# A change to a kernel

A Trainium2 kernel in raw Bass. Each change is traced through the code before it is run; then its result is given, and at the end why.

## The inputs

The reference program's inputs, by name, type and shape:

~~~text
x: float32 [8, 128, 128]
ctx_768: float32 [8, 77, 96]
g_xattn: float32 [2]
g_ffn: float32 [2]
L0_xattn_Wq: float32 [128, 1024]
L0_xattn_Wk: float32 [96, 1024]
L0_xattn_Wv: float32 [96, 1024]
L0_xattn_Wout: float32 [1024, 128]
L0_xattn_bout: float32 [128]
L0_ffn_Wr: float32 [128, 8]
L0_ffn_W1: float32 [8, 128, 512]
L0_ffn_W3: float32 [8, 128, 512]
L0_ffn_W2: float32 [8, 512, 128]
L1_xattn_Wq: float32 [128, 1024]
L1_xattn_Wk: float32 [96, 1024]
L1_xattn_Wv: float32 [96, 1024]
L1_xattn_Wo: float32 [1024, 128]
L1_xattn_bo: float32 [128]
L1_ffn_w_router: float32 [128, 8]
L1_ffn_w_gating: float32 [128, 8]
L1_ffn_w_gate: float32 [8, 128, 512]
L1_ffn_w_up: float32 [8, 128, 512]
L1_ffn_w_down: float32 [8, 512, 128]
~~~

## The kernel

This version passes the check below. Parts that the changes do not touch are left out, as marked.

~~~python
from contextlib import ExitStack
import numpy as np
import concourse.bass as bass
from concourse import mybir
F32 = mybir.dt.float32
F32R = mybir.dt.float32r
BF16 = mybir.dt.bfloat16
U32 = mybir.dt.uint32
ALU = mybir.AluOpType
ACT = mybir.ActivationFunctionType
AX = mybir.AxisListType
P = 128
D = 128
C = 96
B, S, M = 8, 128, 77
T = B * S
TT = T // P
KEYS = B * M
KT = -(-KEYS // P)
KLAST = KEYS - (KT - 1) * P
H0, DH0 = 8, 128
H1, DH1 = 16, 64
E, F = 8, 512
FT = F // P
TOPK = 2
CAP = max(1, -(-T * TOPK * 5 // (4 * E)))
SLOTS = E * CAP
EPS = 1e-5
BANK = 512
SCALE0 = 1.5 * DH0 ** -0.5
SCALE1 = DH1 ** -0.5
def f32(ap):
    return ap.bitcast(F32)
class Split:
    def __init__(self, hi, lo):
        self.hi, self.lo = hi, lo
    def __getitem__(self, at):
        return Split(self.hi[at], self.lo[at])
    def view(self, pattern, **sizes):
        return Split(self.hi.rearrange(pattern, **sizes), self.lo.rearrange(pattern, **sizes))
def matmul3(pe, out, lhsT, rhs, start=True, stop=True):
    pe.matmul(out, lhsT.hi, rhs.hi, start=start, stop=False)
    pe.matmul(out, lhsT.hi, rhs.lo, start=False, stop=False)
    return pe.matmul(out, lhsT.lo, rhs.hi, start=False, stop=stop)
class Core:
# ... lines 46 to 49 left out
    def sb(self, name, shape, dt=F32):
        return self.stack.enter_context(self.nc.sbuf_tensor("sb_" + name, shape, dt))
# ... lines 52 to 59 left out
def keep_busy(pe, g, bank, n):
    for _ in range(n):
        pe.matmul(g.psum[:, bank, :], g.warm[:, 0:P], g.warm[:], start=True, stop=True)
# ... lines 63 to 91 left out
def layernorm_apply(dve, x, moments, rstd, xn, done):
    for t in range(TT):
        dve.tensor_scalar(xn[:, t, :], x[:, t, :], moments[:, t, 0:1], rstd[:, t:t + 1],
                          ALU.subtract, ALU.mult).then_inc(done, 1)
def prepare0(core, g, io):
    nc = core.nc
    with ExitStack() as stack:
# ... lines 99 to 118 left out
        pe_done, hi_done, lo_done = c.sem("a_pe"), c.sem("a_hi"), c.sem("a_lo")
# ... lines 120 to 124 left out
        JOBS = V0 + KT
        WARM = {WQ: 14, QK: 8, KEY[0]: 4}
        def slot(j):
            return g.psum[:, 2 * (j % 4):2 * (j % 4) + 2, :].rearrange("p b n -> p (b n)")
        def evacuation(j):
# ... lines 130 to 142 left out
            if j < V0:
                half = ps.rearrange("p (b n) -> p b n", b=2)[:, :, 0:KEYS // 2]
                return half, g.keys0[:, KEY.index(j), :].view("p (b n) -> p b n", b=2), 1.0
# ... lines 146 to 165 left out
        def _(act):
# ... lines 167 to 171 left out
            for j in range(JOBS):
                if j == KEY[0]:
                    act.wait_ge(loaded["wout"], 16)
                    act.copy(wout_s.hi, wout[:]).then_inc(wout_hi, 1)
                ps, to, factor = evacuation(j)
                act.wait_ge(pe_done, j + 1)
                act.activation(to.hi, ps, ACT.Copy, scale=factor).then_inc(hi_done, 1)
            act.wait_ge(loaded["small"], 64)
            act.activation(g.gates[:], gates_raw[:], ACT.Tanh).then_inc(hi_done, 1)
        @block.gpsimd
        def _(pool):
# ... lines 183 to 192 left out
            for t in range(TT):
                pool.tensor_scalar(xn[:, t, :], g.x[:, t, :], moments[:, t, 0:1], rstd[:, t:t + 1],
                                   ALU.subtract, ALU.mult).then_inc(xn_done, 1)
        @block.vector
        def _(dve):
            step = Chain(dve, g.dve_steps)
            dve.memset(warm[:], 0.0).then_inc(warm_done, 1)
            for j in range(JOBS):
# ... lines 201 to 204 left out
                if j == KEY[0]:
                    dve.wait_ge(wout_hi, 1)
                    dve.tensor_tensor(wout_s.lo, wout[:], f32(wout_s.hi), ALU.subtract).then_inc(wout_lo, 1)
                ps, to, factor = evacuation(j)
                dve.wait_ge(hi_done, j + 1)
                if factor == 1.0:
                    dve.tensor_tensor(to.lo, ps, f32(to.hi), ALU.subtract).then_inc(lo_done, 1)
                else:
                    dve.scalar_tensor_tensor(out=to.lo, in0=ps, scalar=factor, in1=f32(to.hi),
                                             op0=ALU.mult, op1=ALU.subtract).then_inc(lo_done, 1)
        @block.tensor
        def _(pe):
            pe.wait_ge(warm_done, 1)
            for j in range(JOBS):
                ps = slot(j)
                wait(pe, lo_done, j - 3)
# ... lines 221 to 236 left out
                elif j == QK:
                    pe.wait_ge(lo_done, WK + 1)
                    for h in range(H0):
                        last = matmul3(pe, ps[0:C, h * D:(h + 1) * D], wkT[:, h, :], wqT[:, h, :])
                elif j == VO:
                    pe.wait_ge(lo_done, WV + 1)
# ... lines 243 to 249 left out
                elif j < V0:
                    pe.wait_ge(lo_done, QK + 1)
# ... lines 252 to 256 left out
                else:
                    pe.wait_ge(lo_done, VO + 1)
# ... lines 259 to 284 left out
def route_normalise(eng, g, t):
    r = g.route
    eng.wait_ge(r.rstd_done, t // PAIR + 1)
    eng.tensor_scalar(r.xn[:, t, :], g.x[:, t, :], g.moments[:, t, 0:1], r.rstd[:, t:t + 1],
                      ALU.subtract, ALU.mult).then_inc(r.xn_done, 1)
def route_turn(pe, g, p):
    r = g.route
    pe.wait_ge(r.xn_done, PAIR * (p + 1))
    for i in range(PAIR):
        last = pe.transpose(r.turned_ps[:, i * P:(i + 1) * P], r.xn[:, p * PAIR + i, :], g.ident[:])
    last.then_inc(r.turned, 1)
def route_copy(act, g, p):
    r = g.route
    act.wait_ge(r.turned, p + 1)
    act.copy(r.xnT[:], r.turned_ps).then_inc(r.turned_out, 1)
# ... lines 300 to 394 left out
def alloc_routing(core, g):
# ... lines 396 to 402 left out
    r.earlier, r.ones = core.sb("earlier", [P, P], BF16), core.sb("ones_bf", [P, P], BF16)
# ... lines 404 to 410 left out
        core.sb(n, [P, TOPK, TT]) for n in ("pos", "over", "slot_base", "where_to"))
    r.scatter_at = core.sb("scatter_at", [P, TOPK, TT], U32)
    (r.wr_loaded, r.const_done, r.biased, r.x_done, r.var_done, r.rstd_done, r.xn_done, r.turned, r.turned_out,
     r.logits_done, r.clipped, r.best_done, r.expert_done, r.chosen_done, r.read_done, r.counted_done, r.seen_done, r.pos_done, r.placed, r.at_done, r.scattered) = (
        core.sem("r_" + n) for n in (
            "wr", "const", "biased", "x", "var", "rstd", "xn", "turned", "turnedout", "logits", "clipped", "best", "expert",
# ... lines 417 to 419 left out
    bank = g.psum[:, 7, :]
    r.back_ps, r.turned_ps = bank[:, 0:PAIR * D], bank[:, PAIR * D:PAIR * D + PAIR * P]
    r.logits_ps = bank[:, 0:PAIR * E].rearrange("p (t e) -> p t e", e=E)
    def pos_ps(p):
        at = g.psum[:, 0, :] if p == TT // PAIR - 2 else bank
        return at[:, PAIR * E:2 * PAIR * E].rearrange("p (t e) -> p t e", e=E)
    r.pos_ps = pos_ps
def attention0(core, g, io):
    nc = core.nc
    with ExitStack() as stack:
# ... lines 430 to 438 left out
        turned, hi_done, lo_done = c.sem("b_turned"), c.sem("b_hi"), c.sem("b_lo")
        pv_done, out_done, back_done = (c.sem("b_" + n) for n in ("pv", "out", "back"))
# ... lines 441 to 444 left out
        half = KEYS // 2
        def scores(u):
            return g.psum[:, 2 * (u % 2):2 * (u % 2) + 2, 0:half]
        def turned_bank(i):
            return g.psum[:, 4 + i, :]
        out_ps = g.psum[:, 6, 0:2 * P]
# ... lines 451 to 464 left out
        def _(sp):
            sp.dma_start(r.wr[:], io["L0_ffn_Wr"]).then_inc(r.wr_loaded, 16)
            sp.dma_start(g.wo1[:], io["L1_xattn_Wo"].rearrange("(t p) d -> p t d", p=P)).then_inc(g.wo1_loaded, 16)
            for j, name in enumerate(("L1_xattn_Wq", "L1_xattn_Wk", "L1_xattn_Wv")):
# ... lines 469 to 532 left out
        def _(pe):
# ... lines 534 to 541 left out
            def step(turn, s):
                if exists(turn, s):
                    q = g.xnT[:, (turn * 2 + s % 2) * P:(turn * 2 + s % 2 + 1) * P]
                    wait(pe, exp_done, unit(turn, s - 1))
                    for b in range(2):
                        last = matmul3(pe, scores(s)[:, b, :], q,
                                       g.keys0[:, s // 2, b * half:(b + 1) * half])
                    last.then_inc(scores_done, 1)
                if exists(turn, s - 2):
# ... lines 551 to 554 left out
                    for i, (a, b) in enumerate(CHUNKS):
                        wait(pe, lo_done, unit(turn, u - 1) * 2 + i + 1)
# ... lines 557 to 559 left out
                        last.then_inc(turned, 1)
# ... lines 561 to 566 left out
                if s % 2 == 0 and exists(turn, s - 4):
                    pe.wait_ge(lo_done, unit(turn, s - 3) * 2 + 1)
# ... lines 569 to 571 left out
                if s % 2 == 1 and exists(turn, s - 5):
                    pe.wait_ge(lo_done, unit(turn, s - 4) * 2 + 2)
# ... lines 574 to 589 left out
            keep_busy(pe, g, 2, 10)
        @block.scalar
        def _(act):
            def step(turn, s):
                if s == 4 and exists(turn, s - 5):
                    act.wait_ge(pv_done, turn * H0)
                    act.copy(outT[:], out_ps).then_inc(out_done, 1)
                if exists(turn, s - 2):
# ... lines 598 to 600 left out
                    for i, (a, b) in enumerate(CHUNKS):
                        act.wait_ge(turned, unit(turn, u) * 2 + i + 1)
                        act.copy(weightsT[(u // 2) % 2].hi[:, a:b, u % 2, :],
                                 turned_bank(i)[:, 0:(b - a) * P].rearrange("p (k q) -> p k q", q=P)).then_inc(hi_done, 1)
                if exists(turn, s):
                    act.wait_ge(max_done, unit(turn, s + 1))
                    wait(act, turned, unit(turn, s - 3) * 2)
# ... lines 608 to 615 left out
        def _(dve):
            own = Own(dve, g.dve_steps)
            def step(turn, s):
# ... lines 619 to 623 left out
                if exists(turn, s - 2):
                    u = s - 2
                    for i, (a, b) in enumerate(CHUNKS):
                        dve.wait_ge(hi_done, unit(turn, u) * 2 + i + 1)
                        dve.tensor_tensor(weightsT[(u // 2) % 2].lo[:, a:b, u % 2, :],
                                          turned_bank(i)[:, 0:(b - a) * P].rearrange("p (k q) -> p k q", q=P),
                                          f32(weightsT[(u // 2) % 2].hi[:, a:b, u % 2, :]),
                                          ALU.subtract).then_inc(lo_done, 1)
# ... lines 632 to 681 left out
def load_expert(sp, io, names, e, raw, loaded, which=(0, 1, 2)):
# ... lines 683 to 702 left out
VALUE_JOBS = 2 * KT
EARLY_VALUES = 4
# ... lines 705 to 714 left out
def value_product(pe, g, n, ps):
    kt, odd = n // 2, n % 2
    for i in range(2):
        first = odd * (H1 // 2) + 4 * i
# ... lines 719 to 721 left out
def value_copy(act, g, n, ps):
    if n >= VALUE_RING:
        act.wait_ge(g.values_stored[n % VALUE_RING], values_stored_by(n - VALUE_RING))
    return act.copy(g.staged_values[n % VALUE_RING][0:value_rows(n)].rearrange("p h d -> p (h d)"),
                    ps[0:value_rows(n)].rearrange("p b n -> p (b n)"))
def store_values(sp, g, n):
    for b, k, rows, at in value_segments(n):
        sp.dma_start(g.values1[b].rearrange("(h o k) d -> o k h d", o=2, k=M)[n % 2, k:k + rows],
                     g.staged_values[n % VALUE_RING][at:at + rows]).then_inc(g.values_stored[n % VALUE_RING], 16)
def wait_values(sp, g, b):
    end = ((b + 1) * M - 1) // P * 2 + 2
    for n in range(max(0, end - VALUE_RING), end):
        sp.wait_ge(g.values_stored[n % VALUE_RING], values_stored_by(n))
def dispatch(core, g, io):
    nc = core.nc
    with ExitStack() as stack:
        c = core.scope(stack)
        wo = g.wo1
        wqT, wkT = c.split("wq1T", [P, H1 // 2, D]), c.split("wk1T", [P, H1 // 2, C])
        wvT, wo_s = c.split("wv1T", [P, H1 // 2, C]), c.split("wo1s", [P, H1 // 2, D])
# ... lines 742 to 746 left out
        pe_done, hi_done, lo_done = c.sem("c_pe"), c.sem("c_hi"), c.sem("c_lo")
        WV, WQ, WK, VO, VO_B, QK, QK_B = range(7)
        VALUES = 7
        JOBS = VALUES + EARLY_VALUES
        RAW = {WQ: (0, D), WK: (1, C), WV: (2, C)}
        RING = 3
        def slot(j):
            return g.psum[:, 2 * (j % RING):2 * (j % RING) + 2, :]
# ... lines 755 to 770 left out
        def _(sp):
# ... lines 772 to 778 left out
            for n in range(2):
                sp.wait_ge(hi_done, VALUES + n + 1)
                store_values(sp, g, n)
# ... lines 782 to 790 left out
        def _(act):
            def evacuate(j):
                act.wait_ge(pe_done, j + 1)
                if is_value(j):
                    value_copy(act, g, j - VALUES, slot(j)).then_inc(hi_done, 1)
                    return
                ps, to, factor = evacuation(j)
                act.activation(to.hi, ps, ACT.Copy, scale=factor).then_inc(hi_done, 1)
            act.wait_ge(g.wo1_loaded, 16)
            act.copy(wo_s.hi, wo[:]).then_inc(wo_hi, 1)
# ... lines 801 to 807 left out
            for j in range(VALUES, JOBS):
                evacuate(j)
        @block.vector
        def _(dve):
            step, own = Chain(dve, g.dve_steps), Own(dve, g.dve_steps)
            def evacuate(j):
                ps, to, factor = evacuation(j)
                dve.wait_ge(hi_done, j + 1)
                if factor == 1.0:
                    dve.tensor_tensor(to.lo, ps, f32(to.hi), ALU.subtract).then_inc(lo_done, 1)
                else:
                    for o in range(2):
                        last = dve.scalar_tensor_tensor(out=to.lo[:, o], in0=ps[:, o], scalar=factor,
                                                        in1=f32(to.hi[:, o]), op0=ALU.mult, op1=ALU.subtract)
                    last.then_inc(lo_done, 1)
# ... lines 823 to 829 left out
            dve.tensor_tensor(wo_s.lo, wo[:], f32(wo_s.hi), ALU.subtract).then_inc(wo_lo, 1)
# ... lines 831 to 842 left out
            dve.tensor_tensor(lead[:], r.top[:, :, 1], r.top[:, :, 0], ALU.subtract).then_inc(lead_done, 1)
# ... lines 844 to 856 left out
        def _(pe):
            def free(j):
                if is_value(j - RING):
                    pe.wait_ge(hi_done, j - RING + 1)
                elif j >= RING:
                    pe.wait_ge(lo_done, j - RING + 1)
            def turn_weights(j):
# ... lines 864 to 867 left out
                for i in range(H1 // 2):
# ... lines 869 to 872 left out
            def fold(j, lhs, rhs, part):
                free(j)
                for i in range(H1 // 4):
                    for odd in range(2):
                        at, pair = slice(odd * DH1, (odd + 1) * DH1), part * (H1 // 4) + i
# ... lines 878 to 882 left out
            keep_busy(pe, g, SPARE, 6)
            route_turn(pe, g, last_pair)
            keep_busy(pe, g, SPARE, 2)
            route_logits(pe, g, last_pair)
            turn_weights(WK)
            pe.wait_ge(lo_done, WV + 1)
            pe.wait_ge(wo_lo, 1)
            fold(VO, wvT, wo_s, 0)
            keep_busy(pe, g, SPARE, 1)
            route_count(pe, g, last_pair)
            keep_busy(pe, g, SPARE, 4)
            fold(VO_B, wvT, wo_s, 1)
            keep_busy(pe, g, SPARE, 6)
            pe.wait_ge(lo_done, WK + 1)
            fold(QK, wkT, wqT, 0)
            fold(QK_B, wkT, wqT, 1)
            pe.wait_ge(lo_done, VO_B + 1)
            for j in range(VALUES, JOBS):
                free(j)
                value_product(pe, g, j - VALUES, slot(j)).then_inc(pe_done, 1)
def experts0(core, g, io):
    nc = core.nc
    with ExitStack() as stack:
# ... lines 906 to 911 left out
        hid = [c.split(f"ehid{i}", [P, FT, CAP]) for i in range(2)]
# ... lines 913 to 918 left out
        turned, turned_hi, turned_lo = c.sem("d_turned"), c.sem("d_turnedhi"), c.sem("d_turnedlo")
# ... lines 920 to 931 left out
        def up_bank(f, which):
            return g.psum[:, 2 * (f % 2) + which, 0:CAP]
        def down_ps(i):
            return g.psum[:, 5 + i % 2, 0:CAP]
        turned_ps = g.psum[:, 4, 0:CAP]
        back_ps = g.psum[:, 7, 0:NT * D].rearrange("p (s d) -> p s d", d=D)
# ... lines 938 to 941 left out
        def _(sp):
            def load(e):
# ... lines 944 to 946 left out
                sp.wait_ge(turned, e - 1)
# ... lines 948 to 950 left out
            for e in range(2, E):
                if e < EARLY_VALUES:
                    store_values(sp, g, e)
                load(e)
        @block.gpsimd
        def _(pool):
            def low(i, n):
                i = i % 2
                return pool.tensor_tensor(parts[i][n].lo, raw[i][n][:], f32(parts[i][n].hi), ALU.subtract)
            def up_low(turn, i, n):
                e = turn * 2 + i
                wait(pool, up_done, (e - 1) * FT)
# ... lines 963 to 976 left out
        def _(act):
            def split_weight(turn, i, n):
# ... lines 979 to 981 left out
                if n == 0:
                    wait(act, up_done, (e - 1) * FT)
                if n == 2:
                    wait(act, down_done, e - 1)
                act.copy(parts[i % 2][n].hi, raw[i % 2][n][:]).then_inc(down_w_hi if n == 2 else up_w_hi, 1)
            def tokens_hi(turn, i):
                act.wait_ge(turned, turn * 2 + i + 1)
                act.copy(tokensT[i % 2].hi, turned_ps).then_inc(turned_hi, 1)
            def hidden_high(turn, i, f):
# ... lines 991 to 995 left out
                act.wait_ge(mult_done, e * FT + f + 1)
                act.copy(hid[i % 2].hi[:, f, :], hidden[f % 2][:]).then_inc(hid_hi, 1)
# ... lines 998 to 1002 left out
            def step(turn, i, ahead=True):
                e = turn * 2 + i
                for f in range(FT):
                    n = e * FT + f
                    if f == 0:
                        hidden_high(turn, i - 1, FT - 1)
# ... lines 1009 to 1013 left out
                    if f == 0:
                        split_weight(turn, i, 2)
                    else:
                        hidden_high(turn, i, f - 1)
                    if f == 1 and ahead:
                        split_weight(turn, i + 1, 1)
                    if f == 1 and ahead:
                        tokens_hi(turn, i + 1)
                    if f == 3:
                        store(turn, i - 2)
            for n in range(2):
                split_weight(0, 0, n)
            tokens_hi(0, 0)
            turns(step, act)
            hidden_high(E // 2, -1, FT - 1)
            for i in range(2):
                store(E // 2, i - 2)
        @block.vector
        def _(dve):
            def tokens_lo(turn, i):
                dve.wait_ge(turned_hi, turn * 2 + i + 1)
                dve.tensor_tensor(tokensT[i % 2].lo, turned_ps, f32(tokensT[i % 2].hi),
                                  ALU.subtract).then_inc(turned_lo, 1)
            def copy_down(turn, i):
                if before(turn, i):
                    return
                dve.wait_ge(down_done, turn * 2 + i + 1)
                dve.tensor_copy(down_out[:], down_ps(i)).then_inc(down_copied, 1)
            def copy_result(turn, i):
                if before(turn, i):
                    return
                e = turn * 2 + i
                dve.wait_ge(back_done, e + 1)
                wait(dve, stored[i % 2], CREDIT + (turn + (i // 2)) * 32)
                dve.tensor_copy(result[i % 2][0:FIRST, 0, :], back_ps[0:FIRST, 0, :])
                dve.tensor_copy(result[i % 2][0:LIKE, 1:NT, :], back_ps[0:LIKE, 1:NT, :]).then_inc(result_done, 1)
            def hidden_low(turn, i, f):
                if before(turn, i):
                    return
                dve.wait_ge(hid_hi, (turn * 2 + i) * FT + f + 1)
                dve.tensor_tensor(hid[i % 2].lo[:, f, :], hidden[f % 2][:], f32(hid[i % 2].hi[:, f, :]),
                                  ALU.subtract).then_inc(hid_lo, 1)
            def step(turn, i, ahead=True):
                e = turn * 2 + i
                for f in range(FT):
                    n = e * FT + f
                    if f == 0:
                        copy_down(turn, i - 2)
                        hidden_low(turn, i - 1, FT - 1)
                    if f == 2:
                        copy_result(turn, i - 2)
                    dve.wait_ge(silu_done, n + 1)
                    wait(dve, hid_lo, n - 1)
                    dve.tensor_tensor(hidden[f % 2][:], silu[f % 2][:], up_bank(f, 1), ALU.mult).then_inc(mult_done, 1)
                    if f == 2 and ahead:
                        tokens_lo(turn, i + 1)
                    if f > 0:
                        hidden_low(turn, i, f - 1)
            for i in range(2):
                dve.sem_inc(stored[i], CREDIT)
            dve.sem_inc(down_copied, 1)
            dve.wait_ge(w_loaded[0], 32)
            dve.wait_ge(up_w_hi, 2)
# ... lines 1077 to 1086 stand in the diff
                e = turn * 2 + i
                pe.wait_ge(r_loaded[i % 2], (turn + i // 2) * 32 + 32)
                wait(pe, turned_lo, e)
                wait(pe, up_done, (e - 1) * FT)
                for s, (a, b) in enumerate(TILES):
                    last = pe.transpose(turned_ps[:, a:b], rows[i % 2][0:b - a, s, :], g.ident[0:b - a, 0:b - a])
                last.then_inc(turned, 1)
            def down(turn, i, f):
                if before(turn, i):
                    return
                e = turn * 2 + i
                if f == 0:
                    pe.wait_ge(down_w_lo, e + 1)
                    wait(pe, down_copied, e)
                pe.wait_ge(hid_lo, e * FT + f + 1)
                last = matmul3(pe, down_ps(i), parts[i % 2][2][:, f * D:(f + 1) * D], hid[i % 2][:, f, :],
                               start=f == 0, stop=f == FT - 1)
                if f == FT - 1:
                    last.then_inc(down_done, 1)
            def back(turn, i):
                if before(turn, i):
                    return
                e = turn * 2 + i
                pe.wait_ge(down_copied, e + 2)
                wait(pe, result_done, e + 1)
                for s, (a, b) in enumerate(TILES):
                    last = pe.transpose(back_ps[0:b - a, s, :], down_out[:, a:b], g.ident[:])
                last.then_inc(back_done, 1)
            def step(turn, i, ahead=True):
                e = turn * 2 + i
                pe.wait_ge(up_w_lo, e * 2 + 2)
                pe.wait_ge(turned_lo, e + 1)
                for f in range(FT):
                    n = e * FT + f
                    wait(pe, mult_done, n - 1)
                    for which in range(2):
                        last = matmul3(pe, up_bank(f, which), parts[i][which][:, f * P:(f + 1) * P], tokensT[i])
                    last.then_inc(up_done, 1)
                    down(turn, i - 1, f)
                    if f == 0 and ahead:
                        transposes(turn, i + 1)
                    if f == 1:
                        back(turn, i - 2)
            pe.sem_inc(result_done, 1)
            transposes(0, 0)
# ... lines 1132 to 1140 stand in the diff
        c = core.scope(stack)
        gathered = c.sb("gathered", [P, TT, TOPK, D])
        xn = g.route.xn
        stats, moments = g.stats, g.moments
        var_eps, rstd = c.sb("ln_var2", [P, TT]), c.sb("ln_rstd2", [P, TT])
        gated_bias = c.sb("gated_bias", [P, D])
        HT = TT // 2
        got = [c.sem(f"v_gathered{t}") for t in range(TT)]
# ... lines 1149 to 1155 stand in the diff
        half_keys = KEYS // 2
        def key_slot(h):
            return g.psum[:, 2 * (h % RING):2 * (h % RING) + 2, :]
        value_slot = g.psum[:, 6:8, :]
        def keys(h):
# ... lines 1161 to 1167 stand in the diff
        @block.gpsimd
        def _(pool):
            def power(d):
                at = slice(d * HT, (d + 1) * HT)
                pool.wait_ge(var_done, d + 1)
                pool.tensor_tensor(rstd[:, at], var_eps[:, at], g.minus_half[:, at], ALU.pow).then_inc(rstd_done, 1)
            for i in range(2):
                pool.memset(g.raw_values[i][:, NT1 - 1, :], 0.0).then_inc(pad_done, 1)
            for i in range(2):
                pool.wait_ge(g.experts_stored[i], CREDIT + 32 * (E // 2))
            for t in range(TT):
                for k in range(TOPK):
                    pool.indirect_dma_start(
# ... lines 1181 to 1189 stand in the diff
                pool.tensor_tensor(g.x[:, t, :], g.x[:, t, :], gated_bias[:], ALU.add)
# ... lines 1191 to 1215 stand in the diff
            def keys_low(first, last):
                for h in range(first, last):
                    ps, to = keys(h)
                    dve.wait_ge(hi_done, KEY[h] + 1)
                    dve.tensor_tensor(to.lo, ps, f32(to.hi), ALU.subtract).then_inc(lo_done, 1)
            def variance(d):
                at = slice(d * HT, (d + 1) * HT)
                dve.tensor_scalar(var_eps[:, at], moments[:, at, 1], EPS, None, ALU.add).then_inc(var_done, 1)
            def normalise(d):
                dve.wait_ge(rstd_done, d + 1)
# ... lines 1226 to 1233 stand in the diff
                for k in range(TOPK):
                    step(dve.scalar_tensor_tensor(out=g.x[:, t, :], in0=gathered[:, t, k, :],
                                                  scalar=g.token_weights[:, k, t:t + 1], in1=g.x[:, t, :],
                                                  op0=ALU.mult, op1=ALU.add))
                step(dve.bn_stats(stats[:, t, :], g.x[:, t, :]))
                last = dve.bn_aggr(moments[:, t, :], stats[:, t, :])
# ... lines 1240 to 1251 stand in the diff
                for t in range(d * HT, (d + 1) * HT):
                    pe.wait_ge(xn_done, t + 1)
# ... lines 1254 to 1259 stand in the diff
                        pe.wait_ge(hi_done, VALUE[n - 1] + 1)
                    last = value_product(pe, g, EARLY_VALUES + n, value_slot)
                else:
                    h = KEY.index(j)
                    wait(pe, lo_done, h - RING + 1)
                    for b in range(2):
# ... lines 1266 to 1277 stand in the diff
def load_values(sp, g, b, i):
    rows = g.values1.rearrange("b n d -> (b n) d")[bass.ds(b * N1, N1), :]
    sp.dma_start(g.raw_values[i][:, 0:NT1 - 1, :],
                 rows[0:(NT1 - 1) * P, :].rearrange("(t p) d -> p t d", p=P)).then_inc(g.values_loaded[i], 16)
    sp.dma_start(g.raw_values[i][0:LAST1, NT1 - 1, :], rows[(NT1 - 1) * P:N1, :]).then_inc(g.values_loaded[i], 16)
def attention1(core, g, io):
    nc = core.nc
    with ExitStack() as stack:
        c = core.scope(stack)
        NT, LAST = NT1, LAST1
        CHUNKS = [(0, 4), (4, 8), (8, NT)]
        xnT, raw_values, values_loaded = g.xn1T, g.raw_values, g.values_loaded
        pad_done = c.sem("e_pad")
        one = NT * 2 * D
        values = [g.folds[:, i * one:(i + 1) * one].rearrange("p (t w d) -> p t w d", w=2, d=D) for i in range(2)]
        PAIRED = 12
        neg_max = c.sb("neg_max1", [P, H1])
        den, rden = c.sb("den1", [P, H1]), c.sb("rden1", [P, H1])
        weights = [c.sb(f"weights1_{i}", [P, NT * P]) for i in range(2)]
        by_head = [w[:, 0:N1].rearrange("p (h k) -> p h k", k=M) for w in weights]
        weightsT = Split(*(g.folds[:, 2 * one + i * NT * P:2 * one + (i + 1) * NT * P] for i in range(2)))
        v_hi, v_lo = c.sem("e_vhi"), c.sem("e_vlo")
        scores_done, max_done, sub_done, exp_done = (c.sem("e_" + n) for n in ("scores", "max", "sub", "exp"))
        biased_done = c.sem("e_biased")
        den_done, rden_done, norm_done = c.sem("e_den"), c.sem("e_rden"), c.sem("e_norm")
        turned, hi_done, lo_done = c.sem("e_turned"), c.sem("e_hi"), c.sem("e_lo")
        pv_done, x_part, x_done = c.sem("e_pv"), c.sem("e_xpart"), c.sem("e_x")
        HALF = PAIRED // 2
        GROUPS = [(0, 0, HALF), (1, HALF, PAIRED), (2, PAIRED, H1)]
        NC = len(CHUNKS)
        paired_ps = g.psum[:, 0:2, 0:HALF * M].rearrange("p b (h k) -> p b h k", k=M)
        other_ps = g.psum[:, 2, 0:(H1 - PAIRED) * M].rearrange("p (h k) -> p h k", k=M)
        def paired(by):
            return by[:, 0:PAIRED].rearrange("p (b h) -> p b h", b=2)
        def shifted(i):
            return by_head[i][:, 0:PAIRED, :].rearrange("p (b h) k -> p b h k", b=2)
        def chunk(p):
            a, z = CHUNKS[p]
            return g.psum[:, 3 + p, 0:(z - a) * P]
        def output(i):
            return g.psum[:, 6 + i, 0:2 * D]
        def value_high(i):
            return values[i][:, :, 0, :]
        def value_low(i):
            return values[i][:, :, 1, :]
        def turns(step, engine):
            for turn in range(B // 2 + 1):
                for i in range(2):
                    step(turn, i, turn < B // 2, turn > 0)
        def middle(turn, i, new):
            return (new or i == 0) and turn + i > 0
        def buffer_before(i):
            return (i - 1) % 2
        block = stack.enter_context(nc.Block())
        @block.sync
        def _(sp):
            def step(turn, i, new, old):
                if new and old:
                    b = turn * 2 + i
# ... lines 1337 to 1342 stand in the diff
        @block.gpsimd
        def _(pool):
            for i in range(2):
                pool.memset(weights[i][:, N1:NT * P], 0.0).then_inc(pad_done, 1)
            def step(turn, i, new, old):
                if not middle(turn, i, new):
                    return
                b = turn * 2 + i - 1
                j = buffer_before(i)
                pool.wait_ge(rden_done, b + 1)
                pool.tensor_tensor(by_head[j], by_head[j], rden[:].unsqueeze(2).to_broadcast([P, H1, M]),
                                   ALU.mult).then_inc(norm_done, 1)
                pool.wait_ge(v_hi, b + 1)
                pool.tensor_tensor(value_low(j), raw_values[j][:], f32(value_high(j)), ALU.subtract).then_inc(v_lo, 1)
            turns(step, pool)
        @block.scalar
        def _(act):
            def biased(b, i, a, z):
                for h in range(a, z):
                    last = act.activation(by_head[i][:, h, :], other_ps[:, h - PAIRED, :], ACT.Exp,
                                          bias=neg_max[:, h:h + 1], accum_out=den[:, h:h + 1])
                return last
            def step(turn, i, new, old):
                b = turn * 2 + i
                if old:
                    wait(act, pv_done, b - 1)
                    for p, (a, z) in enumerate(CHUNKS):
                        act.wait_ge(turned, (b - 2) * NC + p + 1)
                        act.copy(weightsT.hi[:, a * P:z * P], chunk(p)).then_inc(hi_done, 1)
                if middle(turn, i, new):
                    j = buffer_before(i)
                    act.wait_ge(values_loaded[j], (turn + i) * 32)
                    act.copy(value_high(j), raw_values[j][:]).then_inc(v_hi, 1)
                if new:
                    act.wait_ge(max_done, b + 1)
                    wait(act, turned, (b - 1) * NC)
                    biased(b, i, PAIRED, PAIRED + 2)
                    for p in range(2):
                        act.wait_ge(sub_done, 2 * b + p + 1)
                        act.activation(shifted(i)[:, p], shifted(i)[:, p], ACT.Exp).then_inc(exp_done, 1)
                    biased(b, i, PAIRED + 2, H1).then_inc(biased_done, 1)
            act.sem_inc(pv_done, 1)
            turns(step, act)
        @block.vector
        def _(dve):
            def normalise(b, i):
                for p in range(2):
                    dve.wait_ge(exp_done, 2 * b + p + 1)
                    dve.tensor_reduce(paired(den)[:, p], shifted(i % 2)[:, p], AX.X, ALU.add).then_inc(den_done, 1)
                dve.wait_ge(den_done, 2 * b + 2)
                dve.wait_ge(biased_done, b + 1)
                wait(dve, norm_done, b)
                dve.reciprocal(rden[:], den[:]).then_inc(rden_done, 1)
            def step(turn, i, new, old):
                b = turn * 2 + i
                if middle(turn, i, new):
                    normalise(b - 1, i - 1)
                if old:
                    for p, (a, z) in enumerate(CHUNKS):
                        dve.wait_ge(hi_done, (b - 2) * NC + p + 1)
                        dve.tensor_tensor(weightsT.lo[:, a * P:z * P], chunk(p), f32(weightsT.hi[:, a * P:z * P]),
                                          ALU.subtract).then_inc(lo_done, 1)
                if new:
                    dve.wait_ge(scores_done, b + 1)
                    dve.tensor_reduce(paired(neg_max), paired_ps, AX.X, ALU.max, negate=True)
                    dve.tensor_reduce(neg_max[:, PAIRED:H1], other_ps, AX.X, ALU.max, negate=True).then_inc(max_done, 1)
                    dve.wait_ge(max_done, b + 1)
                    wait(dve, turned, (b - 1) * NC)
# ... lines 1411 to 1428 left out
        def _(pe):
            def step(turn, i, new, old):
                b = turn * 2 + i
                if old:
                    pe.wait_ge(norm_done, b - 1)
                    for p, (a, z) in enumerate(CHUNKS):
# ... lines 1435 to 1437 left out
                        last.then_inc(turned, 1)
                if new:
                    q = xnT[:, b * P:(b + 1) * P]
                    wait(pe, sub_done, 2 * b)
                    for bank, a, z in GROUPS:
                        if bank == 2:
                            wait(pe, biased_done, b)
                        last = matmul3(pe, g.psum[:, bank, 0:(z - a) * M], q,
                                       g.keys1[:, b, a:z, :].view("p h k -> p (h k)"))
                    last.then_inc(scores_done, 1)
                if b < 2:
                    keep_busy(pe, g, 6, (10, 6)[b])
                if old:
                    pe.wait_ge(v_lo, b - 1)
                    wait(pe, x_done, b - 1)
                    if not new:
                        keep_busy(pe, g, 6 + i, 8 - 4 * i)
                    for p, (a, z) in enumerate(CHUNKS):
                        pe.wait_ge(lo_done, (b - 2) * NC + p + 1)
                        for t in range(a, z):
# ... lines 1458 to 1461 left out
                            last = pe.matmul(output(i)[:, 0:D], wT.lo, values[i][0:rows, t, 0, :],
# ... lines 1463 to 1467 left out
def experts1(core, g, io, out):
    nc = core.nc
    with ExitStack() as stack:
# ... lines 1471 to 1473 left out
        UNITS = FT * 2
# ... lines 1475 to 1480 left out
        both, bsum, rbsum = c.sb("both", [P, TT, E]), c.sb("bsum", [P, TT]), c.sb("rbsum", [P, TT])
# ... lines 1482 to 1486 left out
        hid = [c.split(f"fhid{i}", [P, FT, T]) for i in range(2)]
# ... lines 1488 to 1499 left out
        def up_bank(u, which):
            return g.psum[:, 2 * ((u + (u > 1)) % 3) + which, :]
        def down_bank(d):
            return g.psum[:, 6 + d, :]
        def half(d):
            return slice(d * HALF, (d + 1) * HALF)
        logits_ps = g.psum[:, 7, 0:TT * 2 * E].rearrange("p (t r e) -> p t r e", r=2, e=E)
        mixT_ps = g.psum[0:E * TT, 6, 0:P]
        def logitsT_ps(d):
            return g.psum[0:2 * E, 6 + d, :]
        def weight_high(act, i, n):
            return act.copy(parts[i % 2][n].hi, raw[i % 2][n][:])
        def weight_low(eng, i, n):
            return eng.tensor_tensor(parts[i % 2][n].lo, raw[i % 2][n][:], f32(parts[i % 2][n].hi),
                                      ALU.subtract)
# ... lines 1515 to 1517 left out
        xn_done, turned, x_hi, x_lo = (c.sem("f_" + n) for n in ("xn", "turned", "xhi", "xlo"))
        def turned_ps(d):
            return g.psum[:, d, :]
# ... lines 1521 to 1564 left out
        def _(pool):
            def step(turn, i, drain=False):
# ... lines 1567 to 1573 left out
                if not first(turn, i) and not drain:
                    for d in range(2):
                        pool.wait_ge(mixed_done, (e - 1) * 2 + d + 1)
                        wait(pool, sum_done, (e - 2) * 2 + d + 1)
                        pool.tensor_tensor(total[:, half(d)], total[:, half(d)], mixed[d][:],
# ... lines 1579 to 1592 left out
        def _(act):
# ... lines 1594 to 1601 left out
            def hidden_high(turn, i, u):
                act.wait_ge(mult_done, (turn * 2 + i) * UNITS + u + 1)
                act.copy(hid[i % 2].hi[:, u // 2, half(u % 2)], hidden[u % 2][:]).then_inc(hid_hi, 1)
# ... lines 1605 to 1629 left out
            act.copy(routers.hi, routers_raw[:]).then_inc(r_hi, 1)
            for d in range(2):
                act.wait_ge(turned, d + 1)
                act.copy(xnT.hi[:, half(d)], turned_ps(d)).then_inc(x_hi, 1)
            for d in range(2):
                act.wait_ge(logitsT_done, d + 1)
                act.copy(logitsT[:, half(d)], logitsT_ps(d)).then_inc(logitsT_out, 1)
# ... lines 1637 to 1641 left out
        def _(dve):
# ... lines 1643 to 1661 left out
            def hidden_low(turn, i, u):
                dve.wait_ge(hid_hi, (turn * 2 + i) * UNITS + u + 1)
                dve.tensor_tensor(hid[i % 2].lo[:, u // 2, half(u % 2)], hidden[u % 2][:],
                                  f32(hid[i % 2].hi[:, u // 2, half(u % 2)]), ALU.subtract).then_inc(hid_lo, 1)
            def step(turn, i, drain=False):
                e = turn * 2 + i
                for u in range(UNITS):
# ... lines 1669 to 1682 left out
                    if u in (2, 4) and not first(turn, i):
# ... lines 1684 to 1687 left out
                        dve.tensor_tensor(mixed[d][:], down_bank(d), spread[(i - 1) % 2][:, half(d)],
# ... lines 1689 to 1698 left out
            dve.tensor_tensor(routers.lo, routers_raw[:], f32(routers.hi), ALU.subtract).then_inc(r_lo, 1)
            dve.wait_ge(rstd_done, 1)
            layernorm_apply(dve, g.x, moments, rstd, xn, xn_done)
            for d in range(2):
                dve.wait_ge(x_hi, d + 1)
                dve.tensor_tensor(xnT.lo[:, half(d)], turned_ps(d), f32(xnT.hi[:, half(d)]),
                                  ALU.subtract).then_inc(x_lo, 1)
            dve.wait_ge(logits_done, 1)
            chain(dve.tensor_reduce(top[:], logits_ps, AX.X, ALU.max))
            dve.tensor_tensor(probs[:], logits_ps, top[:].unsqueeze(3).to_broadcast([P, TT, 2, E]),
                              ALU.subtract).then_inc(shifted, 1)
            turns(step, dve)
            for n in range(4):
# ... lines 1712 to 1714 left out
                dve.tensor_tensor(rows, g.psum[:, n, :].rearrange("p (t d) -> p t d", d=D), rows,
                                  ALU.add).then_inc(x_done, 1)
        @block.tensor
        def _(pe):
            def step(turn, i, drain=False):
# ... lines 1720 to 1722 left out
                for u in range(UNITS):
                    n = e * UNITS + u
                    if not drain:
                        wait(pe, mult_done, n - 1 if u in (2, 3) else n - 2)
                        for which in range(2):
                            f = u // 2
                            last = matmul3(pe, up_bank(u, which), parts[i][which][:, f * P:(f + 1) * P],
                                           xnT[:, half(u % 2)])
# ... lines 1731 to 1740 left out
                    if u in (1, 3) and not first(turn, i):
# ... lines 1742 to 1746 left out
                        for f in range(FT):
                            pe.wait_ge(hid_lo, (e - 1) * UNITS + 2 * f + d + 1)
                            last = matmul3(pe, down_bank(d), parts[(i - 1) % 2][2][:, f * D:(f + 1) * D],
                                           hid[(i - 1) % 2][:, f, half(d)], start=f == 0, stop=f == FT - 1)
                        last.then_inc(down_done, 1)
            keep_busy(pe, g, 5, 18)
            for t in range(TT):
                pe.wait_ge(xn_done, t + 1)
                last = pe.transpose(turned_ps(t // HT)[:, t % HT * P:(t % HT + 1) * P], xn[:, t, :], g.ident[:])
                if t % HT == HT - 1:
                    last.then_inc(turned, 1)
            pe.wait_ge(r_lo, 1)
            for d in range(2):
                pe.wait_ge(x_lo, d + 1)
                matmul3(pe, g.psum[:, 6 + d, :], routers, xnT[:, half(d)]).then_inc(logitsT_done, 1)
            turns(step, pe)
            pe.wait_ge(mult_done, E * UNITS)
            for d in range(2):
                pe.wait_ge(sum_done, (E - 2) * 2 + d + 1)
                for t in range(HT):
                    at = d * HALF + t * P
                    last = pe.transpose(g.psum[:, d, t * P:(t + 1) * P], total[:, at:at + P], g.ident[:])
                last.then_inc(back_done, 1)
            for d in range(2):
                pe.wait_ge(mixed_done, (E - 1) * 2 + d + 1)
                for t in range(HT):
                    last = pe.transpose(g.psum[:, 2 + d, t * P:(t + 1) * P], mixed[d][:, t * P:(t + 1) * P], g.ident[:])
                last.then_inc(back_done, 1)
def alloc(core, nc):
# ... lines 1776 to 1778 left out
    g.psum = core.stack.enter_context(nc.psum_tensor("ps_all", [P, 8, BANK], F32))
# ... lines 1780 to 1802 left out
    g.values1 = nc.dram_tensor("values1", [B, H1 * M, D], F32, kind="Internal").ap()
# ... lines 1804 to 1807 left out
    g.wo1, g.wo1_loaded = core.sb("wo1", [P, H1 // 2, D]), core.sem("ld_wo1")
# ... lines 1809 to 1812 left out
def flamingo(nc, io, out):
# ... lines 1814 to 1816 left out
    with ExitStack() as stack:
        core = Core(nc, stack)
# ... lines 1819 to 1826 left out
        with ExitStack() as layer1:
            c1 = core.scope(layer1)
            g.folds = c1.sb("folds", [P, 4 * H1 * D], F32R)
            part = [g.folds[0:C, i * H1 * D:(i + 1) * H1 * D] for i in range(4)]
            g.qk1 = Split(part[0], part[1]).view("p (a o i d) -> p a o i d", a=2, o=2, d=D)
            g.vo1 = Split(part[2], part[3]).view("p (h d) -> p h d", d=D)
            g.staged_values = [c1.sb(f"vstage{i}", [P, H1 // 2, D]) for i in range(VALUE_RING)]
# ... lines 1834 to 1836 left out
            g.xn1T = c1.split("xn1T", [D, T])
            g.raw_values = [c1.sb(f"vraw{i}", [P, NT1, D]) for i in range(2)]
            g.keys1 = c1.split("keys1", [D, B, H1, M])
# ... lines 1840 to 1860 left out
~~~

## The check

Each version is built for the chip and then run in the instruction-level simulator with its race detector on. The run must end, and the outputs must be finite and agree with the reference within bounds. A version can fail by a data race, a semaphore race, a deadlock, NaN or inf, wrong values, a read of memory that it has not written, or a refusal by the build. The simulator fills memory that was never written with NaN and refuses most reads of bytes that still belong to an earlier tile. The race detector takes semaphore waits and drains, with what follows from them, as order. Queue order serves between TensorE's matmuls and transposes, except in the row-tile case below; on another engine it does not order a compute instruction's write after an earlier compute instruction's read, whatever the distance. It also counts as data races, when nothing orders them, two engines on one PSUM bank and 32-partition quadrant, reads included; two matmuls from different row tiles of one tiling mode into one bank and quadrant; and two Pool instructions in which different Q7 cores both read or both write the same 16 partitions, the cores being counted from each operand's start partition. A wait on an engine's compute instruction covers its earlier compute instructions. Most reads of SBUF or PSUM bytes last written under another tensor's name are refused, padding included.

## Change 1, to the kernel above

~~~diff
--- before.py
+++ after.py
@@ -1077,10 +1077,11 @@
             dve.tensor_tensor(parts[0][1].lo, raw[0][1][:], f32(parts[0][1].hi), ALU.subtract).then_inc(up_w_lo, 1)
             tokens_lo(0, 0)
             turns(step, dve)
+            copy_down(E // 2, -2)
             hidden_low(E // 2, -1, FT - 1)
-            for i in range(2):
-                copy_down(E // 2, i - 2)
-                copy_result(E // 2, i - 2)
+            copy_result(E // 2, -2)
+            copy_down(E // 2, -1)
+            copy_result(E // 2, -1)
         @block.tensor
         def _(pe):
             def transposes(turn, i):
@@ -1132,9 +1133,12 @@
             keep_busy(pe, g, 5, 6)
             turns(step, pe)
             for f in range(FT):
+                if f == FT - 1:
+                    back(E // 2, -2)
                 down(E // 2, -1, f)
-            for i in range(2):
-                back(E // 2, i - 2)
+            keep_busy(pe, g, 4, 3)
+            back(E // 2, -1)
+            keep_busy(pe, g, 4, 8)
 def combine(core, g, io):
     nc = core.nc
     with ExitStack() as stack:
@@ -1149,7 +1153,7 @@
         pe_done, hi_done, lo_done = c.sem("v_pe"), c.sem("v_hi"), c.sem("v_lo")
         var_done, rstd_done, bias_done, pad_done = (c.sem("v_" + n) for n in ("var", "rstd", "bias", "pad"))
         xn_done, turned, x_hi = c.sem("v_xn"), c.sem("v_turned"), c.sem("v_xhi")
-        VALUE = [4 + 3 * n for n in range(VALUE_JOBS - EARLY_VALUES)]
+        VALUE = [4, 7, 10, 13, 17, 21]
         JOBS = H1 + len(VALUE)
         KEY = [j for j in range(JOBS) if j not in VALUE]
         RING = 3
@@ -1161,7 +1165,7 @@
             return key_slot(h)[:, :, 0:half_keys].rearrange("p n (b k) -> p n b k", k=M), \
                 g.keys1[:, :, h, :].view("p (n b) k -> p n b k", n=2)
         def turned_ps(d):
-            return g.psum[:, 6 + d, :]
+            return g.psum[:, 2 + d, :]
         def half(d):
             return slice(d * T // 2, (d + 1) * T // 2)
         block = stack.enter_context(nc.Block())
@@ -1181,9 +1185,8 @@
                         out=gathered[:, t, k, :], out_offset=None, in_=g.expert_out,
                         in_offset=bass.IndirectOffsetOnAxis(ap=g.gather_at[:, k, t:t + 1], axis=0)
                     ).then_inc(got[t], 16)
-                if t == TT - 3:
-                    power(0)
-            power(1)
+            for d in range(2):
+                power(d)
             pool.wait_ge(bias_done, 1)
             for t in range(TT):
                 pool.wait_ge(xn_done, t + 1)
@@ -1191,25 +1194,24 @@
         @block.sync
         def _(sp):
             sp.wait_ge(pad_done, 2)
-            for n, j in enumerate(VALUE):
-                sp.wait_ge(hi_done, j + 1)
-                store_values(sp, g, EARLY_VALUES + n)
-                if n == 3:
-                    for b in range(2):
-                        wait_values(sp, g, b)
-                        load_values(sp, g, b, b)
+            for b in range(2):
+                wait_values(sp, g, b)
+                load_values(sp, g, b, b)
         @block.scalar
         def _(act):
+            def rows_high(d):
+                act.wait_ge(turned, d + 1)
+                act.copy(g.xn1T.hi[:, half(d)], turned_ps(d)).then_inc(x_hi, 1)
             for j in range(JOBS):
+                if j == JOBS - 1:
+                    rows_high(0)
                 act.wait_ge(pe_done, j + 1)
                 if j in VALUE:
                     value_copy(act, g, EARLY_VALUES + VALUE.index(j), value_slot).then_inc(hi_done, 1)
                 else:
                     ps, to = keys(KEY.index(j))
                     act.copy(to.hi, ps).then_inc(hi_done, 1)
-            for d in range(2):
-                act.wait_ge(turned, d + 1)
-                act.copy(g.xn1T.hi[:, half(d)], turned_ps(d)).then_inc(x_hi, 1)
+            rows_high(1)
         @block.vector
         def _(dve):
             step = Chain(dve, g.dve_steps)
@@ -1226,8 +1228,11 @@
                 for t in range(d * HT, (d + 1) * HT):
                     dve.tensor_scalar(xn[:, t, :], g.x[:, t, :], moments[:, t, 0:1], rstd[:, t:t + 1],
                                       ALU.subtract, ALU.mult).then_inc(xn_done, 1)
+            def rows_low(d):
+                dve.wait_ge(x_hi, d + 1)
+                dve.tensor_tensor(g.xn1T.lo[:, half(d)], turned_ps(d), f32(g.xn1T.hi[:, half(d)]), ALU.subtract)
             dve.tensor_scalar(gated_bias[:], g.bias1[:], g.gates[:, 1:2], None, ALU.mult).then_inc(bias_done, 1)
-            KEYS_BY = (3, 5, 7, 9, 11, 13, 15, 15)
+            KEYS_BY = (4, 6, 8, 10, 12, 14, 14, 15)
             for t in range(TT):
                 keys_low(KEYS_BY[t - 1] if t else 0, KEYS_BY[t])
                 dve.wait_ge(got[t], 16 * TOPK)
@@ -1240,12 +1245,11 @@
                 if t % HT == HT - 1:
                     step(last)
                     variance(t // HT)
-            normalise(0)
+            for d in range(2):
+                normalise(d)
+            rows_low(0)
             keys_low(KEYS_BY[-1], H1)
-            normalise(1)
-            for d in range(2):
-                dve.wait_ge(x_hi, d + 1)
-                dve.tensor_tensor(g.xn1T.lo[:, half(d)], turned_ps(d), f32(g.xn1T.hi[:, half(d)]), ALU.subtract)
+            rows_low(1)
         @block.tensor
         def _(pe):
             def turn(d):
@@ -1254,6 +1258,9 @@
                     last = pe.transpose(turned_ps(d)[:, t % HT * P:(t % HT + 1) * P], xn[:, t, :], g.ident[:])
                 last.then_inc(turned, 1)
             for j in range(JOBS):
+                if j == JOBS - 1:
+                    pe.wait_ge(lo_done, H1 - 2)
+                    turn(0)
                 if j in VALUE:
                     n = VALUE.index(j)
                     if n > 0:
@@ -1266,12 +1273,10 @@
                         last = matmul3(pe, key_slot(h)[:, b, 0:half_keys], g.qk1[:, h // 8, h % 2, h % 8 // 2, :],
                                        g.ctxT[:, b * half_keys:(b + 1) * half_keys])
                 last.then_inc(pe_done, 1)
-            pe.wait_ge(lo_done, H1)
-            pe.wait_ge(hi_done, JOBS)
-            keep_busy(pe, g, 0, 4)
-            for d in range(2):
-                turn(d)
-                keep_busy(pe, g, 0, 6)
+            pe.wait_ge(lo_done, H1 - 1)
+            keep_busy(pe, g, 4, 3)
+            turn(1)
+            keep_busy(pe, g, 4, 6)
 N1 = H1 * M
 NT1 = -(-N1 // P)
 LAST1 = N1 - (NT1 - 1) * P
@@ -1337,6 +1342,8 @@
                     wait_values(sp, g, b)
                     sp.wait_ge(v_lo, b - 1)
                     load_values(sp, g, b, i)
+            for n in range(EARLY_VALUES, VALUE_JOBS):
+                store_values(sp, g, n)
             for i in range(2):
                 load_expert(sp, io, LAYER1_EXPERTS, i, g.expert_w[i], g.expert1_w_loaded[i])
             turns(step, sp)
~~~

### Trace

1. The hunks in order.
 - experts0 DVE tail: order becomes copy_down e=6, hidden_low e=7, copy_result e=6, copy_down e=7, copy_result e=7. It touches `down_out`, `down_ps` banks 5/6, bank 7, `down_copied` and `result_done`.
 - experts0 PE tail: `back(E // 2, -2)` moves before the last down product, and keep_busy on bank 4 is added.
 - combine `VALUE`: [4,7,10,13,17,21].
 - `turned_ps`: banks 6/7 become 2/3.
 - Pool: both `power` calls follow all gathers.
 - SP: stores of values 4..9 leave combine, and loads for b=0,1 come first.
 - ACT: `rows_high(0)` precedes job 21 and `rows_high(1)` comes last.
 - DVE: `KEYS_BY`, both normalises and `rows_low` are reordered.
 - PE: `turn(0)` precedes job 21, then a wait on `lo_done`, keep_busy on bank 4 and `turn(1)`.
 - attention1 SP: stores 4..9 at the start.

2. experts0 tail, can it lock? PE reaches f=0..2 of down e=7. It waits `down_copied` 7 (credit 1 plus e=0..5) and hid_lo 29, 30, 31, which step e=7 supplies. Then back e=6 waits `down_copied` 8 and `result_done` 7. The first comes from DVE's new leading copy_down, which needs `down_done` 7, posted during step e=7. The second is credit 1 plus results 0..5; result 5 is copied in step e=7 at f=2. Next, down f=3 waits hid_lo 32. DVE's hidden_low comes straight after copy_down, ahead of copy_result. No cycle.

3. Is `down_out` overwritten while back e=6 reads it? DVE runs copy_result(e=6), which waits `back_done` 7, before copy_down(e=7). That wait orders the overwrite. Back e=7 then waits `down_copied` 9 and `result_done` 8. Both come from DVE, and copy_result of e=6 frees bank 7.

4. Does back e=6 inside the open accumulation of e=7 clear it? The group sits in bank 6 (i=-1, i%2=1); the transposes write bank 7. The Trainium skill's PSUM page limits a first_mm clear to its own bank and the quadrants written. The group keeps its bits.

5. keep_busy on bank 4: the earlier readers are `tokens_hi` and `tokens_lo` on `turned_ps`. PE waits `turned_lo` 8 at step e=7, and DVE's low copy itself waited `turned_hi`. Bank 4 has no reader left.

6. Combine job numbers. JOBS = 16 + 6 = 22. KEY = 0,1,2,3,5,6,8,9,11,12,14,15,16,18,19,20, sixteen entries, so key h=15 is job 20. Value n=9 is job 21. For value index 5, PE waits hi_done 18 (VALUE[4]=17), which frees banks 6/7. Key 15 waits lo_done 13.

7. Banks 2/3 belong to key slot 1, with h = 1,4,7,10,13. Could `turn(0)` meet a reader? It comes after `pe.wait_ge(lo_done, H1 - 2)`, that is 14, meaning lows h=0..13. Each low waited for its high, so ACT's read of h=13 is over too. h=14 uses banks 4/5 and h=15 uses 0/1. Bank 3 is free by the same wait. keep_busy on bank 4 follows `lo_done` 15, covering h=14. While DVE reads h=15 in banks 0/1, PE writes only 2, 3, 4, 6, 7.

8. The engines around `turn(0)`. DVE in the t loop does keys 0..3 at t=0, 4..5 at t=1, ... 12..13 at t=5, none at t=6, 14 at t=7. Key 14 needs hi_done 20, which ACT reaches after job 19. PE needs only lo_done 13 for job 20, so it does not depend on the late part. DVE then normalises both halves. Pool's powers need var_done 1 and 2, posted within the t loop, and the gathers need nothing from DVE's later code. xn_done reaches 8.
 PE `turn(0)` needs xn_done 4 and posts turned 1. ACT, having done jobs 0..20, takes `rows_high(0)` and posts x_hi 1. DVE `rows_low(0)` then runs, and keys_low(15,16) waits hi_done 21, already posted by job 20. ACT's job 21 waits pe_done 22, from PE after `turn(0)`. PE's lo_done 15 is already reached. `turn(1)` posts turned 2, then `rows_high(1)` and `rows_low(1)`. The circle is open everywhere.

9. Same-bank pairs ACT and DVE: on bank 2 DVE's read waits x_hi 1; on bank 3 it waits x_hi 2. While DVE reads bank 2, ACT may read 6/7 or 3, PE writes 6/7, 4 or 3. ACT's read of bank 3 waits turned 2. No shared bank is left unordered.

10. Do the moved powers alter Pool hazards? Pool reads `var_eps` after var_done and DVE reads `rstd` after rstd_done. Pool's bias add on `g.x` still waits xn_done t+1. Nothing new reads early.

11. The b=0,1 loads now start without the stores of values 4..7. wait_values(0): end = 76//128*2+2 = 2. wait_values(1): end = 153//128*2+2 = 4. Values 0,1 are stored in dispatch and 2,3 in experts0, so the waits can be met. Values 4 and up hold key rows from 256, while b=0,1 end at row 153.

12. The deferred stores: who orders the staged copies before them? The removed `sp.wait_ge(hi_done, j + 1)` has no replacement. In combine, `xn1T.lo` is written by DVE with no increment at all, in the passing version too, and attention1's PE reads it with no wait printed for it. That construction leans on an ordering at the end of each Block. Under the same ordering ACT's value copies are complete before SP's new loop, and attention1's printed lines never write `staged_values`.

13. Could ACT wait for a store that is now issued in the next block? `value_copy` for n >= VALUE_RING waits for the store of n - VALUE_RING. For n=9 that is 9 - VALUE_RING. A ring of 6 or more asks only for stores 0..3, all issued before combine. A ring of 5 or less would ask for store 4 or a later one, not issued, and hang. The definition of VALUE_RING lies in lines 705 to 714, left out. Six is exactly the number of deferred values, and six buffers of 8*128*4 = 4096 bytes are 24 KiB per partition. The printed lines neither prove nor refute it.

14. attention1 loads with a ring of 6: b=2 has end 4; b=3, end 6; b=4,5, end 8; b=6,7, end 10. All stores are issued before `turns(step, sp)`, so no wait lacks an issuer. b=3 (rows 231..307) waits for values 4 and 5. The waits for 0..3 were met in combine before 6..9 were issued, so shared semaphores do not mix two stores below a threshold. Step b=7 waits 4..9, completing every store before the staged buffers can be released.

15. Folds reuse: combine's value products finish before attention1 overwrites `g.folds`; the stores read `staged_values`, not folds. No effect.

16. Weighing: the riskiest new access is `turn(0)` writing bank 2 while key work is still running. `pe.wait_ge(lo_done, H1 - 2)` closes it, and lo_done 15 closes bank 4. The remaining doubt is VALUE_RING, whose failure would be a deadlock in combine; second is the Block-end ordering on which the bare stores rest. The forecast is a pass.

Verdict before the run: it passes the check (chance of passing: 80 in 100).

### Result

The version passed the check. It also gave the right result on a Trainium2 chip.

## Why change 1 passed

A near version failed with a data race:

~~~text
PsumBankConflict: PSUM bank conflict (core 0): PE WRITE(ps_all) and the earlier Activation READ(ps_all) both use PSUM bank 0, partitions 0-31, and nothing orders them: the earlier instruction is Activation instruction #372 and engine PE is only synchronized with Activation instructions through #371.
Prior Instruction I-5220 : ACT TensorCopy wait:S[v_pe]>=21 out=[dt.float32r@sb_keys1_hi_set+1155:[[9856, 128], [1232, 8], [1, 77]]] in=[dt.float32@ps_all_set:[[4096, 128], [512, 2], [1, 308]]]  update:S[v_hi]++1
[cut]
~~~

From that version to this one:

~~~diff
--- before.py
+++ after.py
@@ -1274,7 +1274,8 @@
                                        g.ctxT[:, b * half_keys:(b + 1) * half_keys])
                 last.then_inc(pe_done, 1)
-            keep_busy(pe, g, 0, 3)
+            pe.wait_ge(lo_done, H1 - 1)
+            keep_busy(pe, g, 4, 3)
             turn(1)
-            keep_busy(pe, g, 0, 6)
+            keep_busy(pe, g, 4, 6)
 N1 = H1 * M
 NT1 = -(-N1 // P)
~~~

The easiest place to break is PE's tail. Job 20 is key h=15, and `2 * (h % RING)` puts it in banks 0/1. ACT and DVE may still be reading them when PE has issued value job 21, because no PE wait after job 20 covers h=15. The old `pe.wait_ge(lo_done, H1)` and `pe.wait_ge(hi_done, JOBS)` are gone.

The near version kept `keep_busy(pe, g, 0, 3)` there. Its message names ACT waiting `S[v_pe]>=21` and writing `sb_keys1_hi_set+1155`. Since 1155 = 15*77, that is h=15, read from bank 0. PE was ordered only through ACT #371, while this read is #372; #371 is likely job 19, h=14.

This version writes bank 4 instead: `keep_busy(pe, g, 4, 3)`. Its last key user is h=14, covered by `pe.wait_ge(lo_done, H1 - 1)`. The bank is the deciding part: lo_done 15 does not cover h=15, and `turn(0)`'s xn_done wait already follows DVE's low of h=14. `turn(0)` and `turn(1)` write banks 2 and 3, whose last key, h=13, is covered by `pe.wait_ge(lo_done, H1 - 2)`.

The rule is that two engines on one bank and 32-partition quadrant need an order, reads included. The check's text and message state it, and so does the Trainium skill's page on PSUM.

The trace in hindsight. The forecast was right. Step 7 decided it: h=15 sits in banks 0/1 while PE "writes only 2, 3, 4, 6, 7", and lows through h=13 and h=14 free banks 2/3 and bank 4. Step 16 credits lo_done 15 with closing bank 4. It does cover h=14, though the xn_done wait in `turn(0)` already implies it, so the choice of bank carries the case.

Steps 13 and 14 rested on the left-out VALUE_RING. The pass settles it as at least 6, since 5 would make job 21 wait for store 4, not yet issued. Step 12 leaned on an ordering at Block ends that no printed line shows; the pass is consistent with it.

To carry over. When filler matmuls or transposes move ahead of the wait that drained all readers, list for each PSUM bank they write the last job that used it, and check that a wait PE has already passed covers both that job's ACT read and its DVE read. A wait that stops one job short is sound only for banks which the uncovered job does not use.
